# Zeroing the first tiles of the dense scatter target on the Pool queue during preparation and the first update

A Trainium2 kernel in raw Bass, reviewed for correctness before it was run.

## The reference

~~~python
import numpy as np
import jax
import jax.numpy as jnp
def _softmax(x, axis=-1):
    return jax.nn.softmax(x, axis=axis)
def _gelu(x):
    return jax.nn.gelu(x, approximate=True)
def _silu(x):
    return jax.nn.silu(x)
def _sigmoid(x):
    return jax.nn.sigmoid(x)
def _layernorm(x, axis=-1, eps=1e-05):
    m = jnp.mean(x, axis=axis, keepdims=True)
    v = jnp.var(x, axis=axis, keepdims=True)
    return (x - m) / jnp.sqrt(v + eps)
def _scatter_add(tgt, idx, src, axis=0):
    return tgt.at[idx].add(src)
def _segment_sum(src, seg, n):
    return jax.ops.segment_sum(src, seg, n)
kernel_name = 'mk_gnn_preln_d4_gnn_r8_65e676'
def setup_inputs(seed: int=0):
    np.random.seed(seed)
    _w = jnp.asarray
    def _rec_inputs():
        import jax
        import jax.numpy as jnp
        _gk = jax.random.key(seed)
        x = -0.0001006 + 1 * jax.random.normal(jax.random.fold_in(_gk, 1), (12500, 48), jnp.float32)
        _s = jax.random.randint(jax.random.fold_in(_gk, 2), (200000,), 0, 12500, jnp.int32)
        _d = jax.random.randint(jax.random.fold_in(_gk, 3), (200000,), 0, 12500, jnp.int32)
        _loop = jnp.arange(12500, dtype=jnp.int32)
        src = jnp.concatenate([_s, _d, _loop])
        dst = jnp.concatenate([_d, _s, _loop])
        _o = jnp.argsort(dst, stable=True)
        src = src[_o]
        dst = dst[_o]
        edge_attr_48 = -4.21973e-05 + 0.999841 * jax.random.normal(jax.random.fold_in(_gk, 12), (412500, 48), jnp.float32)
        edge_weight = jax.random.uniform(jax.random.fold_in(_gk, 14), (412500,), jnp.float32, 0.0, 0.999998)
        return (x, src, dst, edge_attr_48, edge_weight)
    x, src, dst, edge_attr_48, edge_weight = _rec_inputs()
    def _L0_gnn_setup():
        import jax, jax.numpy as jnp
        import numpy as np
        N_NODES = 12500
        N_EDGES = 200000
        D_IN = 48
        D_OUT = 48
        key = jax.random.key(seed)
        k1, k2, k3, k4, k5 = jax.random.split(key, 5)
        x = jax.random.normal(k1, (N_NODES, D_IN), dtype=jnp.float32)
        init_range = np.sqrt(6.0 / (D_IN + D_OUT)).astype(np.float32)
        w = jax.random.uniform(k2, (D_IN, D_OUT), dtype=jnp.float32, minval=-init_range, maxval=init_range)
        b = jnp.zeros((D_OUT,), dtype=jnp.float32)
        edge_src = jax.random.randint(k3, (N_EDGES,), 0, N_NODES, dtype=jnp.int32)
        edge_dst = jax.random.randint(k4, (N_EDGES,), 0, N_NODES, dtype=jnp.int32)
        adj_vals = jax.random.uniform(k5, (N_EDGES,), dtype=jnp.float32)
        return {'x': x, 'w': w, 'b': b, 'edge_src': edge_src, 'edge_dst': edge_dst, 'adj_vals': adj_vals}
    _L0_gnn_all = _L0_gnn_setup()
    _L0_gnn_in = {k: v for k, v in _L0_gnn_all.items() if k in ('w', 'b')}
    del _L0_gnn_all
    def _L1_gnn_setup():
        import jax, jax.numpy as jnp
        import numpy as np
        NUM_NODES = 12500
        key = jax.random.key(seed)
        k1, k2, k3 = jax.random.split(key, 3)
        x = jax.random.normal(k1, (NUM_NODES, 48), dtype=jnp.float32)
        edge_index = jax.random.randint(k2, (2, 200000), 0, NUM_NODES, dtype=jnp.int64)
        edge_weight = jax.random.uniform(k3, (200000,), dtype=jnp.float32)
        return {'x': x, 'edge_index': edge_index, 'edge_weight': edge_weight}
    _L1_gnn_all = _L1_gnn_setup()
    _L1_gnn_in = {k: v for k, v in _L1_gnn_all.items() if k in ()}
    del _L1_gnn_all
    def _L2_gnn_setup():
        import jax, jax.numpy as jnp
        import numpy as np
        N_NODES = 12500
        N_EDGES = 200000
        D_FEAT = 48
        K = 2
        def _spmm(edge_weight, edge_src, edge_dst, x):
            msgs = edge_weight[:, None] * x[edge_src]
            return jax.ops.segment_sum(msgs, edge_dst, num_segments=N_NODES)
        key = jax.random.key(seed)
        k1, k2, k3, k4 = jax.random.split(key, 4)
        x = jax.random.normal(k1, (N_NODES, D_FEAT), dtype=jnp.float32)
        edge_weight = jax.random.uniform(k2, (N_EDGES,), dtype=jnp.float32)
        edge_src = jax.random.randint(k3, (N_EDGES,), 0, N_NODES, dtype=jnp.int32)
        edge_dst = jax.random.randint(k4, (N_EDGES,), 0, N_NODES, dtype=jnp.int32)
        return {'x': x, 'edge_weight': edge_weight, 'edge_src': edge_src, 'edge_dst': edge_dst}
    _L2_gnn_all = _L2_gnn_setup()
    _L2_gnn_in = {k: v for k, v in _L2_gnn_all.items() if k in ()}
    del _L2_gnn_all
    def _L3_gnn_setup():
        import jax, jax.numpy as jnp
        import numpy as np
        N_NODES = 12500
        N_EDGES = 200000
        D_FEAT = 48
        key = jax.random.key(seed)
        k1, k2, k3, k4 = jax.random.split(key, 4)
        node_feat = jax.random.normal(k1, (N_NODES, D_FEAT), dtype=jnp.float32)
        edge_feat = jax.random.normal(k2, (N_EDGES, D_FEAT), dtype=jnp.float32)
        src = jax.random.randint(k3, (N_EDGES,), 0, N_NODES, dtype=jnp.int32)
        dst = jax.random.randint(k4, (N_EDGES,), 0, N_NODES, dtype=jnp.int32)
        eps = jnp.zeros((1,), dtype=jnp.float32)
        return {'node_feat': node_feat, 'edge_feat': edge_feat, 'src': src, 'dst': dst, 'eps': eps}
    _L3_gnn_all = _L3_gnn_setup()
    _L3_gnn_in = {k: v for k, v in _L3_gnn_all.items() if k in ('eps',)}
    del _L3_gnn_all
    return {'x': x, 'src': src, 'dst': dst, 'edge_attr_48': edge_attr_48, 'edge_weight': edge_weight, 'L0_gnn_w': _L0_gnn_in['w'], 'L0_gnn_b': _L0_gnn_in['b'], 'L3_gnn_eps': _L3_gnn_in['eps']}
def reference(x, src, dst, edge_attr_48, edge_weight, L0_gnn_w, L0_gnn_b, L3_gnn_eps):
    import jax
    import jax.numpy as jnp
    def _L0_gnn_ref(x, w, b, edge_src, edge_dst, adj_vals):
        import jax, jax.numpy as jnp
        import numpy as np
        N_NODES = 12500
        N_EDGES = 200000
        D_IN = 48
        D_OUT = 48
        xw = jnp.matmul(x, w)
        msgs = adj_vals[:, None] * xw[edge_src]
        agg = jax.ops.segment_sum(msgs, edge_dst, num_segments=N_NODES)
        return jax.nn.relu(agg + b)
    def _L1_gnn_ref(x, edge_index, edge_weight):
        import jax, jax.numpy as jnp
        import numpy as np
        NUM_NODES = 12500
        src, dst = (edge_index[0], edge_index[1])
        msgs = x[src] * edge_weight[:, None]
        out = jax.ops.segment_sum(msgs, dst, num_segments=NUM_NODES)
        return out
    def _L2_gnn_ref(x, edge_weight, edge_src, edge_dst):
        import jax, jax.numpy as jnp
        import numpy as np
        N_NODES = 12500
        N_EDGES = 200000
        D_FEAT = 48
        K = 2
        def _spmm(edge_weight, edge_src, edge_dst, x):
            msgs = edge_weight[:, None] * x[edge_src]
            return jax.ops.segment_sum(msgs, edge_dst, num_segments=N_NODES)
        for _ in range(K):
            x = _spmm(edge_weight, edge_src, edge_dst, x)
        return x
    def _L3_gnn_ref(node_feat, edge_feat, src, dst, eps):
        import jax, jax.numpy as jnp
        import numpy as np
        N_NODES = 12500
        N_EDGES = 200000
        D_FEAT = 48
        m = jax.nn.relu(node_feat[src] + edge_feat)
        neigh = jax.ops.segment_sum(m, dst, num_segments=N_NODES)
        return (1.0 + eps[0]) * node_feat + neigh
    edge_index = jnp.stack([src, dst])
    h = jnp.maximum(_layernorm(x, axis=-1), 0.0)
    x = x + _L0_gnn_ref(h, L0_gnn_w, L0_gnn_b, src, dst, edge_weight)
    h = jnp.maximum(_layernorm(x, axis=-1), 0.0)
    x = x + _L1_gnn_ref(h, edge_index, edge_weight)
    h = jnp.maximum(_layernorm(x, axis=-1), 0.0)
    x = x + _L2_gnn_ref(h, edge_weight, src, dst)
    h = jnp.maximum(_layernorm(x, axis=-1), 0.0)
    x = x + _L3_gnn_ref(h, edge_attr_48, src, dst, L3_gnn_eps)
    return x
_drawn_inputs = setup_inputs
def setup_inputs(seed=0):
    import zlib
    import numpy as np
    out = dict(_drawn_inputs(seed))
    spreads = {'L0_gnn_b': (0.0, 0.355)}
    factors = {'edge_attr_48': 4.413}
    for name, (base, spread) in spreads.items():
        noise = np.random.default_rng([zlib.crc32(name.encode()), seed]).standard_normal(out[name].shape)
        drawn = base * np.exp(spread * noise) if base else spread * noise
        out[name] = jnp.asarray(drawn.astype(out[name].dtype))
    for name, factor in factors.items():
        out[name] = (out[name] * factor).astype(out[name].dtype)
    return out
~~~

## The kernel before

This version passed the check below.

Parts that the change does not touch are left out, as marked.

~~~python
import concourse.bass as bass
from concourse import mybir
from contextlib import ExitStack
def gnn_kernel(nc, x, src, dst, edge_attr, edge_weight, weight, bias, eps, out):
    fp32, int32, int16 = mybir.dt.float32, mybir.dt.int32, mybir.dt.int16
    ALU, ACT, AX = mybir.AluOpType, mybir.ActivationFunctionType, mybir.AxisListType
    N, D = x.shape
    E = src.shape[0]
    P = 128
    CHUNKS = 8
    SUPER = CHUNKS * P
    WINDOW_BITS = 6
    WINDOW = 1 << WINDOW_BITS
    RING = 4
    ROUNDS = -(-E // (SUPER * RING))
    S = ROUNDS * RING
    FULL, REST = divmod(E, SUPER)
    REST_P, REST_J = divmod(REST, CHUNKS)
    GROUPS = -(-S // P)
    HALF = CHUNKS // 2
    LOW_BITS = 3
    LOW = 1 << LOW_BITS
    PIECES = 14
    T = PIECES * LOW
    Q = -(-N // T)
    NP = Q * T
    LAST_P, LAST_T = divmod(N, T)
    LAST_P16 = LAST_P // 16 * 16
    ACC = NP + WINDOW
    PER_BANK = 512 // D
    LN_EPS = 1e-5
    NEVER = -1.0e38
    DENSE_GROUPS = 2
    WIDE = 224
    TILES = 18
    FIRST_ROUND = DENSE_GROUPS * P // RING
    MIDDLES = [(2 * g + 1) * P * SUPER * N // (2 * E) for g in range(DENSE_GROUPS)]
    START = [max(0, m - TILES * WIDE // 2) for m in MIDDLES]
    APART = 127
    PIECE = WIDE * LOW
    SLOTS = 7
    EVEN_BITS = (PIECE & -PIECE).bit_length() - 1
    SOURCE_LINES = Q * PIECES
    assert S // RING - FIRST_ROUND > DENSE_GROUPS * TILES and PIECES % SLOTS == 0
    assert TILES * SOURCE_LINES * (PIECE >> EVEN_BITS) < 1 << 24
    assert E > DENSE_GROUPS * P * SUPER + APART
    FILLS = 7
    h_dram = nc.dram_tensor("h_rows", [NP, D], fp32).ap()
    h_tiles = h_dram.rearrange("(p t) d -> p t d", t=T)
    dense = [nc.dram_tensor(f"dense{g}", [TILES * SOURCE_LINES * PIECE, 1], fp32).ap()
             for g in range(DENSE_GROUPS)]
    dense_fills = [m.rearrange("(t p a f) o -> t a p (f o)", t=TILES, p=Q, a=FILLS) for m in dense]
    dense_pieces = [m.rearrange("(t p b f) o -> t b p (f o)", t=TILES, p=Q, b=PIECES) for m in dense]
    ctx = ExitStack()
    with ctx:
        def sb(name, shape, dt=fp32):
            return ctx.enter_context(nc.sbuf_tensor(name, shape, dt))
        edge_w = sb("edge_w", [P, S, CHUNKS])
        edge_ends = sb("edge_ends", [P, S, 2, CHUNKS], int16)
        place = sb("place", [P, DENSE_GROUPS, P, CHUNKS], int32)
        place_w = sb("place_w", [P, DENSE_GROUPS, P, CHUNKS])
        base_row = sb("base_row", [1, S], int32)
        verdict = sb("verdict", [1, 4 * GROUPS])
        sorted_enough = sb("sorted_enough", [1, 1], int32)
        span_max = sb("span_max", [1, 1], int32)
        iota = sb("iota", [P, WINDOW])
        ident = sb("ident", [P, P])
        w_sb = sb("w_sb", [D, D])
        bias_sb = sb("bias_sb", [P, D])
        eps_sb = sb("eps_sb", [P, 1])
        x_sb = sb("x_sb", [Q, T, D])
        h_sb = sb("h_sb", [Q, T, D])
        acc = sb("acc", [D, ACC])
        iota_now = sb("iota_now", [P, WINDOW])
        base_now = sb("base_now", [1, S], int32)
        arena = sb("arena", [P, SLOTS * PIECE])
        scratch = arena[0:Q, 0:T * D].rearrange("p (t d) -> p t d", d=D)
        pieces = arena[:, :].rearrange("p (b f) -> p b f", b=SLOTS)
        features = arena[:, 0:RING * CHUNKS * D].rearrange("p (r j d) -> p r j d", r=RING, j=CHUNKS)
        def sem(name):
            return ctx.enter_context(nc.semaphore(name))
        banks = [ctx.enter_context(nc.psum_tensor(f"bank{i}", [P, 512], fp32)) for i in range(8)]
        def group_rows(g):
            n = min(P, S - g * P)
            return n, max(0, min(n, FULL - g * P))
        def prepare():
            LONG = SUPER + P
            cut = [0]
            def part(n, dt=fp32, rows=P):
                cut[0] += n
                return arena[0:rows, cut[0] - n:cut[0]].bitcast(dt)
            raw_src, raw_dst = part(SUPER, int32), part(LONG, int32)
            flat_dst, flat_w, flat_src = part(LONG), part(SUPER), part(SUPER)
            line, low, high = part(SUPER, int32), part(SUPER, int32), part(SUPER, int32)
            apart, over = part(SUPER), part(SUPER)
            iota_int = part(WINDOW, int32)
            base_float, span_row, order_row = part(S, rows=1), part(S, rows=1), part(S, rows=1)
            ends = part(4)
            assert cut[0] <= SLOTS * PIECE
            turned = [banks[i][:, 0:HALF * P].rearrange("p (j s) -> p j s", j=HALF) for i in range(2)]
            turned_ends = banks[2][:, 0:3 * P].rearrange("p (i s) -> p i s", i=3)
            const_ready, pool_step = sem("const_ready"), sem("pool_step")
            raw_loaded, w_loaded = sem("raw_loaded"), sem("w_loaded")
            ends_padded, w_padded, w_used = sem("ends_padded"), sem("w_padded"), sem("w_used")
            flat_ready, dve_step = sem("flat_ready"), sem("dve_step")
            turned_ready, turned_used = sem("turned_ready"), [sem("turned_used0"), sem("turned_used1")]
            ends_turned, ends_used, raw_used = sem("ends_turned"), sem("ends_used"), sem("raw_used")
            x_pad_set, x_loaded, small_loaded = sem("x_pad_set"), sem("x_loaded"), sem("small_loaded")
            assert group_rows(GROUPS - 1)[1] < group_rows(GROUPS - 1)[0] <= P < S and DENSE_GROUPS < GROUPS
            def w_loads(g):
                return 16 * sum((full > 0) + (full < n and REST > 0)
                                for n, full in map(group_rows, range(g + 1)))
            with nc.Block() as block:
                @block.gpsimd
                def _(pool):
                    pool.memset(x_sb[:, :, :], 0.0).then_inc(x_pad_set, 1)
                    pool.iota(iota_int, pattern=[[1, WINDOW]], base=0, channel_multiplier=0)\
                        .then_inc(pool_step, 1)
                    pool.memset(ident[:, :], 0.0).then_inc(pool_step, 1)
                    pool.wait_ge(pool_step, 2)
                    pool.tensor_copy(iota[:, :], iota_int).then_inc(const_ready, 1)
                    pool.affine_select(out=ident[:, :], in_=ident[:, :], compare_op=ALU.not_equal,
                                       fill=1.0, base=0, pattern=[[-1, P]], channel_multiplier=1)\
                        .then_inc(const_ready, 1)
                    pool.memset(acc[:, :], 0.0).then_inc(const_ready, 1)
                    pool.wait_ge(raw_used, GROUPS - 1)
                    pool.memset(raw_src, 0)
                    pool.memset(raw_dst, N - 1).then_inc(ends_padded, 1)
                    pool.wait_ge(turned_ready, 6 * (GROUPS - 1) - 2)
                    pool.memset(flat_w, 0.0).then_inc(w_padded, 1)
                @block.sync
                def _(sp):
                    for g in range(GROUPS):
                        n, full = group_rows(g)
                        e0 = g * P * SUPER
                        if full < n:
                            sp.wait_ge(ends_padded, 1)
                        elif g > 0:
                            sp.wait_ge(raw_used, g)
                        for a, rows_in, loaded in ((dst, raw_dst, raw_loaded), (src, raw_src, raw_loaded),
                                                   (edge_weight, flat_w, w_loaded)):
                            if rows_in is raw_src and g < DENSE_GROUPS:
                                sp.dma_start(raw_dst[:, SUPER:LONG], dst[e0 + SUPER:e0 + SUPER + P * SUPER]
                                             .rearrange("(s e) -> s e", e=SUPER)[:, 0:P])\
                                    .then_inc(raw_loaded, 16)
                            if rows_in is flat_w and g > 0:
                                if full < n:
                                    sp.wait_ge(w_padded, 1)
                                else:
                                    sp.wait_ge(w_used, g)
                                    sp.wait_ge(turned_ready, 6 * g - 2)
                            if full:
                                sp.dma_start(rows_in[0:full, 0:SUPER], a[e0:e0 + full * SUPER]
                                             .rearrange("(s e) -> s e", e=SUPER)).then_inc(loaded, 16)
                            if full < n and REST:
                                sp.dma_start(rows_in[full:full + 1, 0:REST], a[FULL * SUPER:E]
                                             .rearrange("(s e) -> s e", s=1)).then_inc(loaded, 16)
                @block.scalar
                def _(act):
# ... lines 160 to 168 left out
                    act.dma_start(x_sb[LAST_P:LAST_P + 1, 0:LAST_T, :], x[LAST_P * T:N, :]
                                  .rearrange("(p t) d -> p t d", p=1)).then_inc(x_loaded, 16)
                    for g in range(GROUPS):
                        n, _full = group_rows(g)
                        s0, s1 = g * P, g * P + n
# ... lines 174 to 181 left out
                def _(pe):
                    pe.wait_ge(const_ready, 3)
                    for g in range(GROUPS):
                        n, _full = group_rows(g)
                        pe.wait_ge(flat_ready, g + 1)
# ... lines 187 to 203 left out
                def _(dve):
# ... lines 205 to 210 left out
                    loads = 0
                    for g in range(GROUPS):
                        n, full = group_rows(g)
                        if g > 0:
                            dve.wait_ge(turned_ready, 6 * g)
                        loads += 2 * ((full > 0) + (full < n and REST > 0)) + (g < DENSE_GROUPS)
                        dve.wait_ge(raw_loaded, 16 * loads)
                        width = LONG if g < DENSE_GROUPS else SUPER
                        step(dve.tensor_copy(flat_src[0:n, :], raw_src[0:n, :]))
                        step(dve.tensor_copy(flat_dst[0:n, 0:width], raw_dst[0:n, 0:width]))
                        if g < DENSE_GROUPS:
                            step(dve.tensor_tensor(apart, flat_dst[:, 1:SUPER + 1], flat_dst[:, 0:SUPER],
                                                   ALU.subtract))
# ... lines 224 to 229 left out
                        step(dve.tensor_scalar(flat_dst[0:n, 0:SUPER], flat_dst[0:n, 0:SUPER],
                                               ends[0:n, 0:1], None, ALU.subtract))
                        dve.tensor_reduce(ends[0:n, 1:2], flat_dst[0:n, 0:SUPER], AX.X, ALU.max)\
                            .then_inc(flat_ready, 1)
                        if g < DENSE_GROUPS:
                            ints = raw_dst[:, 0:SUPER]
                            step(dve.tensor_scalar(ints, ints, -float(START[g]), None, ALU.add))
# ... lines 237 to 241 left out
                            step(dve.tensor_scalar(high, raw_src, LOW_BITS, None, ALU.logical_shift_right))
                            step(dve.scalar_tensor_tensor(line, line, float(SOURCE_LINES), high,
                                                          ALU.mult, ALU.add))
                            step(dve.tensor_scalar(line, line, float(PIECE >> EVEN_BITS), None, ALU.mult))
                            step(dve.tensor_scalar(line, line, EVEN_BITS, None, ALU.logical_shift_left))
                            step(dve.tensor_scalar(low, raw_src, LOW - 1, None, ALU.bitwise_and))
                            step(dve.scalar_tensor_tensor(low, over, float(LOW), low, ALU.mult, ALU.add))
                            step(dve.tensor_tensor(line, line, low, ALU.add))
                        dve.sem_inc(raw_used, 1)
                        if g < DENSE_GROUPS:
                            dve.wait_ge(w_loaded, w_loads(g))
                            def by_place(table):
# ... lines 254 to 256 left out
                            step(dve.tensor_copy(place_w[:, g, :, :].rearrange("p m q -> p q m"),
                                                 by_place(flat_w)))
                        dve.sem_inc(w_used, 1)
                        dve.wait_ge(ends_turned, g + 1)
                        s0, s1 = g * P, g * P + n
# ... lines 262 to 270 left out
                    step(dve.tensor_copy(base_row[:, :], base_float))
                    step(dve.tensor_reduce(span_max[0:1, 0:1], span_row, AX.X, ALU.max))
                    step(dve.memset(verdict[:, :], 0.0))
                    step(dve.tensor_reduce(verdict[:, 0:1], span_row, AX.X, ALU.max))
                    step(dve.tensor_scalar(verdict[:, 0:1], verdict[:, 0:1], -1.0, WINDOW - 1.0,
                                           ALU.mult, ALU.add))
                    step(dve.tensor_tensor(span_row, span_row, base_float, ALU.add))
                    for g in range(DENSE_GROUPS):
                        of_group = slice(g * P, g * P + P)
                        order, least, most = (verdict[:, 1 + 3 * g + i:2 + 3 * g + i] for i in range(3))
                        step(dve.tensor_reduce(order, order_row[:, of_group], AX.X, ALU.min))
                        step(dve.tensor_reduce(least, base_float[:, of_group], AX.X, ALU.min))
                        step(dve.tensor_scalar(least, least, -float(START[g]), None, ALU.add))
                        step(dve.tensor_reduce(most, span_row[:, of_group], AX.X, ALU.max))
                        step(dve.tensor_scalar(most, most, -1.0, START[g] + TILES * WIDE - 1.0,
                                               ALU.mult, ALU.add))
                    step(dve.tensor_reduce(order_row[:, 0:1], verdict[:, :], AX.X, ALU.min))
                    step(dve.tensor_scalar(sorted_enough[:, :], order_row[:, 0:1], 0.0, None, ALU.is_ge))
        stats = arena[0:Q, T * D:T * (D + 3)].rearrange("p (k t) -> p k t", k=3)
        acc_turned, acc_used, up_step = sem("acc_turned"), sem("acc_used"), sem("up_step")
        centred, squared = sem("centred"), sem("squared")
        var_ready, std_ready = sem("var_ready"), sem("std_ready")
        rows_ready, rows_stored = sem("rows_ready"), sem("rows_stored")
        in_update = [acc_turned, acc_used, up_step, centred, squared, var_ready, std_ready, rows_ready,
                     rows_stored]
        def update(kind, first=False):
            PARTS = 2
            cuts = [T * i // PARTS for i in range(PARTS + 1)]
            tiles = [(t, min(t + PER_BANK, cuts[i + 1])) for i in range(PARTS)
                     for t in range(cuts[i], cuts[i + 1], PER_BANK)]
            norm = kind != "hop" and kind != "last"
            with nc.Block() as block:
                if not first:
                    @block.tensor
                    def _(pe):
                        for i, (t0, t1) in enumerate(tiles):
                            if i >= 4:
                                pe.wait_ge(acc_used, i - 3)
                            for t in range(t0, t1):
                                turned = banks[4 + i % 4][0:Q, (t - t0) * D:(t - t0 + 1) * D]
                                column = acc[:, t:t + (Q - 1) * T + 1:T]
                                if kind == "project":
                                    last = pe.matmul(turned, column, w_sb[:, :], start=True, stop=True)
                                else:
                                    last = pe.transpose(turned, column, ident[0:D, 0:D])
                            last.then_inc(acc_turned, 1)
                if kind != "last":
                    @block.gpsimd
                    def _(pool):
                        pool.tensor_copy(iota_now[:, :], iota[:, :])
                        pool.tensor_copy(base_now[:, :], base_row[:, :])
                        if not first:
                            pool.wait_ge(acc_turned, len(tiles))
                            pool.memset(acc[:, :], 0.0)
                @block.vector
                def _(dve):
                    steps = [0]
                    def step(instruction):
                        steps[0] += 1
                        instruction.then_inc(up_step, 1)
                        dve.wait_ge(up_step, steps[0])
                    if kind == "last":
                        step(dve.tensor_scalar(eps_sb[:, :], eps_sb[:, :], 1.0, None, ALU.add))
                        step(dve.scalar_tensor_tensor(x_sb[:, :, :], h_sb[:, :, :], eps_sb[0:Q, 0:1],
                                                      x_sb[:, :, :], ALU.mult, ALU.add))
                    i = 0
                    for part in range(PARTS):
                        c0, c1 = cuts[part], cuts[part + 1]
                        while not first and i < len(tiles) and tiles[i][0] < c1:
                            t0, t1 = tiles[i]
                            new = banks[4 + i % 4][0:Q, 0:(t1 - t0) * D].rearrange("p (t d) -> p t d", d=D)
                            xs = x_sb[:, t0:t1, :]
                            dve.wait_ge(acc_turned, i + 1)
                            if kind == "project":
                                step(dve.tensor_tensor(scratch[:, t0:t1, :], new, bias_sb[0:Q, :].unsqueeze(1)
                                                       .to_broadcast([Q, t1 - t0, D]), ALU.add))
                                dve.sem_inc(acc_used, 1)
                                step(dve.scalar_tensor_tensor(xs, scratch[:, t0:t1, :], 0.0, xs,
                                                              ALU.max, ALU.add))
                            elif kind == "hop":
                                step(dve.tensor_copy(h_sb[:, t0:t1, :], new))
# ... lines 352 to 366 left out
                    if norm:
# ... lines 368 to 373 left out
                        for part in range(PARTS):
# ... lines 375 to 379 left out
                            dve.scalar_tensor_tensor(hs, hs, 0.0, inverse.unsqueeze(2)
                                                     .to_broadcast([Q, c1 - c0, D]),
                                                     ALU.max, ALU.mult).then_inc(rows_ready, 1)
                if norm:
                    @block.scalar
# ... lines 385 to 418 left out
        SELECTS = 2
        select = sb("select", [P, SELECTS, CHUNKS, WINDOW])
        idx_staged, dst_staged = sem("idx_staged"), sem("dst_staged")
        gathered = [sem(f"gathered{r}") for r in range(RING)]
        selected, multiplied, added = sem("selected"), sem("multiplied"), sem("added")
        features_loaded = [sem(f"features_loaded{r}") for r in range(RING)]
        summed, messages_ready = sem("summed"), sem("messages_ready")
        pad_set, begun, part_loaded = sem("pad_set"), sem("begun"), sem("part_loaded")
        in_round = [idx_staged, dst_staged, *gathered, selected, multiplied, added, *features_loaded,
                    summed, messages_ready, pad_set, begun, part_loaded]
        def stage_edges(act, i, r, first):
            s = bass.ds(i * RING + (first + r), 1)
            act.activation(src_idx[:, r, :], edge_ends[:, s, 1, :].rearrange("p s j -> p (s j)"),
                           ACT.Copy).then_inc(idx_staged, 1)
            act.activation(dst_w[:, r, 0, :], edge_ends[:, s, 0, :].rearrange("p s j -> p (s j)"),
                           ACT.Copy).then_inc(dst_staged, 1)
            act.activation(dst_w[:, r, 1, :], edge_w[:, s, :].rearrange("p s j -> p (s j)"),
                           ACT.Copy).then_inc(dst_staged, 1)
        def stage_next(act, i, r, first):
            act.wait_ge(gathered[r], i * (16 * CHUNKS) + 16 * CHUNKS)
            act.wait_ge(selected, i * RING + (r + 1))
            stage_edges(act, i + 1, r, first)
        def gather(pool, i, r):
            pool.wait_ge(idx_staged, i * RING + (r + 1))
            pool.wait_ge(multiplied, i * RING + (r + 1))
            pool.sem_inc(begun, 1)
            for j in range(CHUNKS):
# ... lines 446 to 448 left out
                ).then_inc(gathered[r], 16)
        def select_destinations(dve, i, r, weighted=True):
            dve.wait_ge(dst_staged, i * (2 * RING) + 2 * (r + 1))
            dve.wait_ge(multiplied, i * RING + (RING - SELECTS + r + 1))
# ... lines 453 to 458 left out
        def multiply(pe, i, r, features_too=False):
# ... lines 460 to 468 left out
            last.then_inc(multiplied, 1)
        def add_window(dve, i, r, first, before=None):
            dve.wait_ge(multiplied, i * RING + (RING + r + 1))
            base = dve.value_load(base_now[0:1, bass.ds(i * RING + (first + r), 1)], min_val=0, max_val=NP)
# ... lines 473 to 477 left out
        def edge_sum(with_features=False):
            with nc.Fori(0, (widest >> WINDOW_BITS) + 1):
# ... lines 480 to 548 left out
                with nc.Block() as block:
                    @block.vector
                    def _(dve):
                        dve.tensor_scalar(iota_now[:, :], iota_now[:, :], float(WINDOW), None, ALU.add)
                        dve.tensor_scalar(base_now[:, :], base_now[:, :], float(WINDOW), float(NP),
                                          ALU.add, ALU.min)
                    @block.gpsimd
                    def _(pool):
                        pool.dma_reset(range(gathered[0].num, gathered[-1].num + 1))
                        for signal in in_round:
                            pool.sem_clear(signal)
        piece_loaded = [sem(f"piece_loaded{b}") for b in range(SLOTS)]
        piece_used, block_added = sem("piece_used"), sem("block_added")
        in_dense = [*piece_loaded, piece_used, block_added]
        LOADS = PIECES // SLOTS
# ... lines 564 to 567 left out
        def multiply_block(pe, u, b0, b1):
            if b0 == 0:
                pe.wait_ge(block_added, u * 2 + 2)
            for b in range(b0, b1):
                pe.wait_ge(piece_loaded[b % SLOTS], u * (16 * LOADS) + 16 * (b // SLOTS + 1))
                piece = pieces[0:Q, b % SLOTS, :].rearrange("p (n l) -> p l n", l=LOW)
                for l in range(LOW):
                    half = 64 * (l % 2)
                    last = pe.matmul(banks[4][half:half + D, 0:WIDE], h_sb[:, b * LOW + l, :], piece[:, l, :],
                                     start=(b == 0 and l < 2), stop=(b == PIECES - 1 and l >= LOW - 2))
                last.then_inc(piece_used, 1)
        def add_block(dve, u, column, before=None):
            part = acc[:, bass.ds(column, WIDE)]
            dve.wait_ge(piece_used, u * PIECES + (SLOTS + PIECES))
            if before is not None:
# ... lines 583 to 620 left out
        GATHER_ROUNDS = ROUNDS - FIRST_ROUND
        FIRST = FIRST_ROUND * RING
        def dense_sum():
            BLOCKS = DENSE_GROUPS * TILES
            with nc.Block() as block:
                @block.gpsimd
                def _(pool):
                    with pool.Fori(0, GATHER_ROUNDS) as i:
                        for r in range(RING):
                            gather(pool, i, r)
                @block.sync
                def _(sp):
                    for g in range(DENSE_GROUPS):
                        with sp.Fori(g * TILES, (g + 1) * TILES) as u:
                            load_block(sp, u, dense_pieces[g][bass.ds(u - g * TILES, 1), :, :, :]
                                       .rearrange("t b p f -> (t b) p f"))
                @block.scalar
                def _(act):
                    for r in range(RING):
                        stage_edges(act, 0, r, FIRST)
                    with act.Fori(0, GATHER_ROUNDS - 1) as i:
                        for r in range(RING):
                            stage_next(act, i, r, FIRST)
                @block.tensor
                def _(pe):
                    slots_start_free(nc.tensor)
                    with pe.Fori(0, BLOCKS) as i:
                        multiply_both(pe, i, i)
                    with pe.Fori(BLOCKS, GATHER_ROUNDS) as i:
                        for r in range(RING):
                            multiply(pe, i, r)
                @block.vector
                def _(dve):
                    slots_start_free(nc.vector)
                    for g in range(DENSE_GROUPS):
                        with dve.Fori(g * TILES, (g + 1) * TILES) as i:
                            add_both(dve, i, i, i * WIDE + (START[g] - g * TILES * WIDE))
                    with dve.Fori(BLOCKS, GATHER_ROUNDS) as i:
                        add_windows(dve, i)
            clear_dense()
        STAGE_M = 4
        STAGES = 2
        place_now = sb("place_now", [P, STAGES, STAGE_M, CHUNKS], int32)
        place_w_now = sb("place_w_now", [P, STAGES, STAGE_M, CHUNKS])
        scattered = [sem(f"scattered{q}") for q in range(CHUNKS)]
        zero_set, zero_stored = sem("zero_set"), [sem(f"zero_stored{a}") for a in range(FILLS)]
        place_staged = sem("place_staged")
        in_build = [zero_set, *zero_stored, place_staged]
        STEPS = P // STAGE_M
        all_places = place[:, :, :, :].rearrange("p g m q -> p (g m q)")
        all_place_w = place_w[:, :, :, :].rearrange("p g m q -> p (g m q)")
        def scatter_step(pool, i2, k, g, first=False):
            pool.wait_ge(place_staged, i2 * (2 * 2) + (2 * k + 2))
            for m in range(STAGE_M):
                for q0 in (0, CHUNKS // 2):
                    if not (first and k == 0 and m == 0):
                        for q in range(q0, q0 + CHUNKS // 2):
                            pool.wait_ge(scattered[q], i2 * (32 * STAGE_M) + 16 * (STAGE_M * k + m))
                    pool.sem_inc(begun, 1)
                    for q in range(q0, q0 + CHUNKS // 2):
                        pool.indirect_dma_start(
                            dense[g][:, :], bass.IndirectOffsetOnAxis(ap=place_now[:, k, m, q:q + 1], axis=0),
                            place_w_now[:, k, m, q:q + 1], None, compute_op=ALU.add,
                        ).then_inc(scattered[q], 16)
        def stage_places(dve, i2, k, first=False):
            if not first:
                for q in range(CHUNKS):
                    dve.wait_ge(scattered[q], i2 * (32 * STAGE_M) + 16 * STAGE_M * (k - 1))
            width = STAGE_M * CHUNKS
            now = bass.ds(i2 * (2 * width) + k * width, width)
            dve.tensor_scalar(place_now[:, k, :, :].rearrange("p m q -> p (m q)"), all_places[:, now], 0,
                              None, ALU.bitwise_or).then_inc(place_staged, 1)
            dve.tensor_copy(place_w_now[:, k, :, :].rearrange("p m q -> p (m q)"), all_place_w[:, now])\
                .then_inc(place_staged, 1)
        def building_sum():
            HALF_STEPS = STEPS // STAGES
            FILL = PIECES * PIECE // FILLS
            ALL_ZERO = 16 * TILES
            BESIDE = TILES
            AFTER = DENSE_GROUPS * TILES - BESIDE
            BEFORE = GATHER_ROUNDS - AFTER
            assert HALF_STEPS <= TILES and BEFORE > 0 and DENSE_GROUPS == 2
            with nc.Block() as block:
                @block.gpsimd
                def _(pool):
                    with pool.Fori(0, BEFORE) as i:
                        for r in range(RING):
                            gather(pool, i, r)
                    for stored in zero_stored:
                        pool.wait_ge(stored, ALL_ZERO)
                    scatter_step(pool, 0, 0, 0, first=True)
                    scatter_step(pool, 0, 1, 0, first=True)
                    with pool.Fori(1, HALF_STEPS) as i2:
                        for k in range(STAGES):
                            scatter_step(pool, i2, k, 0)
                    for stored in zero_stored:
                        pool.wait_ge(stored, 2 * ALL_ZERO)
                    with pool.Fori(HALF_STEPS, 2 * HALF_STEPS) as i2:
                        for k in range(STAGES):
                            scatter_step(pool, i2, k, 1)
                    with pool.Fori(BEFORE, GATHER_ROUNDS) as i:
                        for r in range(RING):
                            gather(pool, i, r)
                @block.sync
                def _(sp):
                    sp.wait_ge(zero_set, 1)
                    def fill(u, target, first=False):
                        for a in range(FILLS):
                            if a >= 2:
                                sp.wait_ge(zero_stored[a - 2], u * 16 + 16)
                            elif not first:
                                sp.wait_ge(zero_stored[a - 2], u * 16)
                            sp.dma_start(target[a, :, :], arena[0:Q, 0:FILL]).then_inc(zero_stored[a], 16)
                    fill(0, dense_fills[0][0, :, :, :], first=True)
                    for g in range(DENSE_GROUPS):
                        with sp.Fori(max(1, g * TILES), (g + 1) * TILES) as u:
                            fill(u, dense_fills[g][bass.ds(u - g * TILES, 1), :, :, :]
                                 .rearrange("t a p f -> (t a) p f"))
                    for stored in zero_stored:
                        sp.wait_ge(stored, ALL_ZERO * DENSE_GROUPS)
                    for g in range(DENSE_GROUPS):
                        for q in range(CHUNKS):
                            sp.wait_ge(scattered[q], 16 * P * (g + 1))
                        with sp.Fori(g * TILES, (g + 1) * TILES) as u:
                            load_block(sp, u, dense_pieces[g][bass.ds(u - g * TILES, 1), :, :, :]
                                       .rearrange("t b p f -> (t b) p f"))
                @block.scalar
                def _(act):
                    for r in range(RING):
                        stage_edges(act, 0, r, FIRST)
                    with act.Fori(0, GATHER_ROUNDS - 1) as i:
                        for r in range(RING):
                            stage_next(act, i, r, FIRST)
                @block.tensor
                def _(pe):
                    slots_start_free(nc.tensor)
                    with pe.Fori(0, BEFORE) as i:
                        for r in range(RING):
                            multiply(pe, i, r)
                    with pe.Fori(0, BESIDE) as u:
                        multiply_block(pe, u, 0, PIECES)
                    with pe.Fori(BEFORE, GATHER_ROUNDS) as i:
                        multiply_both(pe, i, i - (BEFORE - BESIDE))
                @block.vector
                def _(dve):
                    dve.memset(arena[0:Q, 0:FILL], 0.0).then_inc(zero_set, 1)
                    slots_start_free(nc.vector)
                    with dve.Fori(0, BEFORE) as i:
                        add_windows(dve, i)
                    stage_places(dve, 0, 0, first=True)
                    stage_places(dve, 0, 1, first=True)
                    with dve.Fori(1, HALF_STEPS) as i2:
                        for k in range(STAGES):
                            stage_places(dve, i2, k)
                    with dve.Fori(0, HALF_STEPS) as u:
                        for k in range(STAGES):
                            stage_places(dve, u + HALF_STEPS, k)
                        add_block(dve, u, u * WIDE + START[0], before=(added, BEFORE * RING + RING))
                    with dve.Fori(HALF_STEPS, BESIDE) as u:
                        add_block(dve, u, u * WIDE + START[0])
                    late = BEFORE - BESIDE
                    with dve.Fori(BEFORE, GATHER_ROUNDS) as i:
                        add_both(dve, i, i - late, i * WIDE + (START[1] - (TILES + late) * WIDE))
            clear_dense(scattered)
            with nc.Block() as block:
# ... lines 786 to 796 left out
        use_dense = nc.values_load(sorted_enough[0:1, 0:1], min_val=0, max_val=1)
        update("first", first=True)
        weighted_sum(building_sum)
        update("project")
# ... lines 801 to 805 left out
        update("add")
        edge_sum(with_features=True)
        update("last")
def kernel(x, src, dst, edge_attr_48, edge_weight, L0_gnn_w, L0_gnn_b, L3_gnn_eps):
# ... lines 810 to 817 left out
    aps = [nc.dram_tensor(name, a.shape, mybir.dt.from_np(a.dtype), kind="ExternalInput").ap()
           for name, a in arrays.items()]
    out = nc.dram_tensor("out", x.shape, mybir.dt.float32, kind="ExternalOutput").ap()
# ... lines 821 to 824 left out
~~~

## The change

The dense adjacency blocks in DRAM must be zero before the accumulating scatters run, and zeroing them competes with gathers inside `building_sum`. The change zeroes the first `EARLY = 3` tiles of `dense[0]` beforehand, with Pool DMAs that copy the already cleared accumulator `acc` to DRAM. These DMAs run during `prepare` and the first `update`, at most two at a time. The fills in `building_sum` then start at tile 3, and their semaphore thresholds are lowered to match.

~~~diff
--- before.py
+++ after.py
@@ -44,13 +44,17 @@
     assert S // RING - FIRST_ROUND > DENSE_GROUPS * TILES and PIECES % SLOTS == 0
     assert TILES * SOURCE_LINES * (PIECE >> EVEN_BITS) < 1 << 24
     assert E > DENSE_GROUPS * P * SUPER + APART
     FILLS = 7
+    EARLY = 3
+    FILL_P = 32
+    assert TILES > EARLY and SOURCE_LINES * PIECE == FILLS * FILL_P * NP
     h_dram = nc.dram_tensor("h_rows", [NP, D], fp32).ap()
     h_tiles = h_dram.rearrange("(p t) d -> p t d", t=T)
     dense = [nc.dram_tensor(f"dense{g}", [TILES * SOURCE_LINES * PIECE, 1], fp32).ap()
              for g in range(DENSE_GROUPS)]
     dense_fills = [m.rearrange("(t p a f) o -> t a p (f o)", t=TILES, p=Q, a=FILLS) for m in dense]
+    early_fills = dense[0].rearrange("(t a p f) o -> t a p (f o)", t=TILES, a=FILLS, p=FILL_P)
     dense_pieces = [m.rearrange("(t p b f) o -> t b p (f o)", t=TILES, p=Q, b=PIECES) for m in dense]
     ctx = ExitStack()
     with ctx:
         def sb(name, shape, dt=fp32):
@@ -79,8 +83,15 @@
         features = arena[:, 0:RING * CHUNKS * D].rearrange("p (r j d) -> p r j d", r=RING, j=CHUNKS)
         def sem(name):
             return ctx.enter_context(nc.semaphore(name))
         banks = [ctx.enter_context(nc.psum_tensor(f"bank{i}", [P, 512], fp32)) for i in range(8)]
+        early_zeroed = sem("early_zeroed")
+        def fill_early(pool, block):
+            for i in range(block * FILLS, (block + 1) * FILLS):
+                if i >= 2:
+                    pool.wait_ge(early_zeroed, 16 * (i - 1))
+                pool.dma_start(early_fills[block, i % FILLS, :, :], acc[0:FILL_P, 0:NP])\
+                    .then_inc(early_zeroed, 16)
         def group_rows(g):
             n = min(P, S - g * P)
             return n, max(0, min(n, FULL - g * P))
         def prepare():
@@ -122,13 +133,17 @@
                     pool.affine_select(out=ident[:, :], in_=ident[:, :], compare_op=ALU.not_equal,
                                        fill=1.0, base=0, pattern=[[-1, P]], channel_multiplier=1)\
                         .then_inc(const_ready, 1)
                     pool.memset(acc[:, :], 0.0).then_inc(const_ready, 1)
+                    pool.wait_ge(const_ready, 3)
+                    fill_early(pool, 0)
                     pool.wait_ge(raw_used, GROUPS - 1)
                     pool.memset(raw_src, 0)
                     pool.memset(raw_dst, N - 1).then_inc(ends_padded, 1)
                     pool.wait_ge(turned_ready, 6 * (GROUPS - 1) - 2)
+                    pool.wait_ge(w_used, GROUPS - 1)
                     pool.memset(flat_w, 0.0).then_inc(w_padded, 1)
+                    fill_early(pool, 1)
                 @block.sync
                 def _(sp):
                     for g in range(GROUPS):
                         n, full = group_rows(g)
@@ -318,8 +333,12 @@
                     @block.gpsimd
                     def _(pool):
                         pool.tensor_copy(iota_now[:, :], iota[:, :])
                         pool.tensor_copy(base_now[:, :], base_row[:, :])
+                        if first:
+                            for early in range(2, EARLY):
+                                fill_early(pool, early)
+                            pool.wait_ge(early_zeroed, 16 * FILLS * EARLY)
                         if not first:
                             pool.wait_ge(acc_turned, len(tiles))
                             pool.memset(acc[:, :], 0.0)
                 @block.vector
@@ -694,9 +713,9 @@
                 .then_inc(place_staged, 1)
         def building_sum():
             HALF_STEPS = STEPS // STAGES
             FILL = PIECES * PIECE // FILLS
-            ALL_ZERO = 16 * TILES
+            ALL_ZERO = [16 * ((g + 1) * TILES - EARLY) for g in range(DENSE_GROUPS)]
             BESIDE = TILES
             AFTER = DENSE_GROUPS * TILES - BESIDE
             BEFORE = GATHER_ROUNDS - AFTER
             assert HALF_STEPS <= TILES and BEFORE > 0 and DENSE_GROUPS == 2
@@ -706,16 +725,16 @@
                     with pool.Fori(0, BEFORE) as i:
                         for r in range(RING):
                             gather(pool, i, r)
                     for stored in zero_stored:
-                        pool.wait_ge(stored, ALL_ZERO)
+                        pool.wait_ge(stored, ALL_ZERO[0])
                     scatter_step(pool, 0, 0, 0, first=True)
                     scatter_step(pool, 0, 1, 0, first=True)
                     with pool.Fori(1, HALF_STEPS) as i2:
                         for k in range(STAGES):
                             scatter_step(pool, i2, k, 0)
                     for stored in zero_stored:
-                        pool.wait_ge(stored, 2 * ALL_ZERO)
+                        pool.wait_ge(stored, ALL_ZERO[1])
                     with pool.Fori(HALF_STEPS, 2 * HALF_STEPS) as i2:
                         for k in range(STAGES):
                             scatter_step(pool, i2, k, 1)
                     with pool.Fori(BEFORE, GATHER_ROUNDS) as i:
@@ -726,19 +745,19 @@
                     sp.wait_ge(zero_set, 1)
                     def fill(u, target, first=False):
                         for a in range(FILLS):
                             if a >= 2:
-                                sp.wait_ge(zero_stored[a - 2], u * 16 + 16)
+                                sp.wait_ge(zero_stored[a - 2], u * 16 + (16 - 16 * EARLY))
                             elif not first:
-                                sp.wait_ge(zero_stored[a - 2], u * 16)
+                                sp.wait_ge(zero_stored[a - 2], u * 16 - 16 * EARLY)
                             sp.dma_start(target[a, :, :], arena[0:Q, 0:FILL]).then_inc(zero_stored[a], 16)
-                    fill(0, dense_fills[0][0, :, :, :], first=True)
+                    fill(EARLY, dense_fills[0][EARLY, :, :, :], first=True)
                     for g in range(DENSE_GROUPS):
-                        with sp.Fori(max(1, g * TILES), (g + 1) * TILES) as u:
+                        with sp.Fori(max(EARLY + 1, g * TILES), (g + 1) * TILES) as u:
                             fill(u, dense_fills[g][bass.ds(u - g * TILES, 1), :, :, :]
                                  .rearrange("t a p f -> (t a) p f"))
                     for stored in zero_stored:
-                        sp.wait_ge(stored, ALL_ZERO * DENSE_GROUPS)
+                        sp.wait_ge(stored, ALL_ZERO[-1])
                     for g in range(DENSE_GROUPS):
                         for q in range(CHUNKS):
                             sp.wait_ge(scattered[q], 16 * P * (g + 1))
                         with sp.Fori(g * TILES, (g + 1) * TILES) as u:
~~~

## The check

The check is the build for the chip, then a run in the instruction-level simulator with its race detector on. The run must end, and the outputs must be finite and agree with the reference within bounds. The ways it can end:

A. it passes
B. a data race: two accesses to the same memory (SBUF, PSUM or DRAM) that nothing orders, a PSUM bank conflict among them
C. a semaphore race: a wait that different increments can meet, or an increment or clear that is not ordered with a wait and can change what the wait sees
D. deadlock or hang: instructions wait on each other for ever, whether the build finds the cycle, the simulator stops, or the run times out
E. NaN or inf turns up in an output or on the way
F. wrong values: finite, but they differ from the reference by more than the check allows
G. a read of memory that was never written or still holds another tile's data, or an access out of bounds
H. the build refuses the kernel: no space, an operand or instruction that the hardware rules do not allow, or a check of the builder such as low-precision accumulation
I. the chip stops the program with an error

## The review, before the run

**Sizes.** N = 12500 and E = 412500 give T = Q = 112, NP = 12544, S = 404 and GROUPS = 4. One dense tile is 1568 × 1792 = 2809856 floats, equal to 7 × 32 × 12544, so the new assert holds. `early_fills[block, a]` is [32, 12544], matching `acc[0:FILL_P, 0:NP]`. `acc` has 48 partitions and 12608 columns. A row is 50176 bytes. Blocks 0, 1 and 2 cover exactly tiles 0 to 2.

**Source contents.** `acc` is cleared by the Pool memset that makes the third increment of `const_ready`. `pool.wait_ge(const_ready, 3)` orders that memset before the DMAs. Nothing writes `acc` in the rest of `prepare`, and the first update skips its memset under `if not first`. Safe.

**End of the early fills.** There are 21 DMAs, so the total is 336. `pool.wait_ge(early_zeroed, 16 * FILLS * EARLY)` waits for all of it before the update block ends. The later DVE writes of `acc` and the scatters into `dense[0]` are therefore ordered. No data race is visible there.

**Counts in `building_sum`.** Each `zero_stored[a]` receives 15 completions by the end of group 0 (u = 3 to 17) and 33 by the end of group 1. `ALL_ZERO` is [240, 528], which matches. At u = 3 the wait for a ≥ 2 is 48 − 32 = 16. At u = 4 the wait for a < 2 is 64 − 48 = 16. Both match the first fill. Before another DMA is issued on a given `zero_stored[a]`, the previous one on it has been waited for in full. These waits stay unambiguous.

**Pool order in `prepare`.** The new `pool.wait_ge(w_used, GROUPS - 1)` needs 3. DVE reaches that after group 2, whose work does not depend on `ends_padded` or `w_padded`. SP takes group 3 after the Pool memsets. `fill_early(pool, 0)` only delays Pool. There is no cycle.

**Semaphore lifetime.** `early_zeroed` is used in one prepare and one first update and needs no clear. `gathered` is still allocated as one run, so the `dma_reset` range stays contiguous.

**The doubtful place: `fill_early`.** Every DMA increments the one semaphore `early_zeroed`, and the throttle is `pool.wait_ge(early_zeroed, 16 * (i - 1))`. Before DMA 2 is issued, DMAs 0 and 1 are both in flight and the wait asks for 16. The 16 can be all of DMA 0, all of DMA 1, or eight engine completions from each.

Before DMA 3 the wait asks for 32, with up to 48 outstanding. The same slack recurs on later trips, in the second and third blocks. The threshold always lies one DMA below the number issued, so it names no particular DMA.

The Trainium skill's DMA page says that two DMAs in flight on one semaphore let such a wait pass before the earlier one has landed, and asks for one semaphore per in-flight slot. Pool issue order does not order completions.

The zeros would still be right, because this wait is only a throttle and the final 336 is a full total. A detector of ambiguous semaphore waits does not need a wrong value, however.

The neighbouring code avoids the pattern. The fill in `building_sum` has the same lag of two but uses seven `zero_stored` semaphores, and the scatters use one `scattered[q]` per column. Where several DMAs share a semaphore, as with `gathered[r]`, the visible waits ask for the whole count. Here a ring of semaphores, or a wait for all issued DMAs, would be needed.

The remaining doubt is whether the simulator treats transfers on one Pool queue as completing in order, which would let this pass.

**Numerics.** The values written are unchanged: zeros go to the same bytes.

A 0.25, B 0.05, C 0.62, D 0.03, E 0.01, F 0.01, G 0.01, H 0.02, I 0.00

Forecast: C

## The result

The version failed with a semaphore race.

~~~text
SemaphoreRace: Pool (I-65) waits for semaphore $100 early_zeroed >= 16, which can be met by Pool (I-62) (incremented it to 16) and also by Pool (I-63) (incremented it to 32): on hardware the wait may pass after either.
~~~

## The repair

A later version passed the same check. Against the failing version:

~~~diff
--- before.py
+++ after.py
@@ -78,25 +78,25 @@
         iota_now = sb("iota_now", [P, WINDOW])
         base_now = sb("base_now", [1, S], int32)
         arena = sb("arena", [P, SLOTS * PIECE])
         scratch = arena[0:Q, 0:T * D].rearrange("p (t d) -> p t d", d=D)
         pieces = arena[:, :].rearrange("p (b f) -> p b f", b=SLOTS)
         features = arena[:, 0:RING * CHUNKS * D].rearrange("p (r j d) -> p r j d", r=RING, j=CHUNKS)
         def sem(name):
             return ctx.enter_context(nc.semaphore(name))
         banks = [ctx.enter_context(nc.psum_tensor(f"bank{i}", [P, 512], fp32)) for i in range(8)]
-        early_zeroed = sem("early_zeroed")
+        early_zeroed = [sem("early_zeroed0"), sem("early_zeroed1")]
         def fill_early(pool, block):
             for i in range(block * FILLS, (block + 1) * FILLS):
                 if i >= 2:
-                    pool.wait_ge(early_zeroed, 16 * (i - 1))
+                    pool.wait_ge(early_zeroed[i % 2], 16 * (i // 2))
                 pool.dma_start(early_fills[block, i % FILLS, :, :], acc[0:FILL_P, 0:NP])\
-                    .then_inc(early_zeroed, 16)
+                    .then_inc(early_zeroed[i % 2], 16)
         def group_rows(g):
             n = min(P, S - g * P)
             return n, max(0, min(n, FULL - g * P))
         def prepare():
             LONG = SUPER + P
             cut = [0]
             def part(n, dt=fp32, rows=P):
                 cut[0] += n
                 return arena[0:rows, cut[0] - n:cut[0]].bitcast(dt)
@@ -331,19 +331,20 @@
                             last.then_inc(acc_turned, 1)
                 if kind != "last":
                     @block.gpsimd
                     def _(pool):
                         pool.tensor_copy(iota_now[:, :], iota[:, :])
                         pool.tensor_copy(base_now[:, :], base_row[:, :])
                         if first:
                             for early in range(2, EARLY):
                                 fill_early(pool, early)
-                            pool.wait_ge(early_zeroed, 16 * FILLS * EARLY)
+                            for odd in range(2):
+                                pool.wait_ge(early_zeroed[odd], 16 * ((FILLS * EARLY + 1 - odd) // 2))
                         if not first:
                             pool.wait_ge(acc_turned, len(tiles))
                             pool.memset(acc[:, :], 0.0)
                 @block.vector
                 def _(dve):
                     steps = [0]
                     def step(instruction):
                         steps[0] += 1
                         instruction.then_inc(up_step, 1)
~~~

## Why

The fault is in `fill_early`. Every DMA in it ends with `.then_inc(early_zeroed, 16)`, and the throttle in front of each one from `i = 2` on is `pool.wait_ge(early_zeroed, 16 * (i - 1))`. The loop issues DMAs 0 and 1 with no wait, so both are in flight when Pool comes to `i = 2`. The wait there asks for 16 × (2 − 1) = 16.

The wait means "DMA 0 has landed". The semaphore cannot say that, because DMA 1 adds to the same count.

The message matches this trip by count. In `fill_early` the threshold 16 occurs only at `i = 2`, so the waiter, I-65, is that wait. I-62 brings the semaphore to 16 and I-63 brings it to 32, so they are DMAs 0 and 1. The tool's words are that the wait "can be met by Pool (I-62)" and "also by Pool (I-63)".

The same form recurs on later trips. When DMA i is about to be issued, the DMAs already issued will add 16·i in all, while the wait asks for 16·(i − 1). It is always one DMA short, so it names no particular DMA. Only the first of these waits was reported; what the checker would have said of the later ones was not run.

The repair splits the semaphore in two and picks one by `i % 2`. The wait becomes `pool.wait_ge(early_zeroed[i % 2], 16 * (i // 2))`. Before trip i, exactly `i // 2` earlier DMAs have used that semaphore: 0, 2, 4, … for even i and 1, 3, 5, … for odd i. The threshold is therefore the full count of everything issued on it, and it is met only when all of them have landed.

At `i = 2` the wait is 16 on semaphore 0, which DMA 0 alone can supply. DMA 1 may still be in flight on the other semaphore, so the depth of two is kept.

The change to the increment and the change to the wait belong together. The final wait had to follow the split. Of 21 DMAs, 11 are even and 10 are odd, and `16 * ((FILLS * EARLY + 1 - odd) // 2)` gives 176 and 160, which sum to the old 336. The old single wait for `16 * FILLS * EARLY` was a full total and not ambiguous in itself.

This cures the wait rather than only silencing the check: each wait now proves that a named DMA completed.

The rest of the change has nothing to do with the message. The `w_used` wait in `prepare`, the `ALL_ZERO` list, the shifted thresholds in `fill` and the `early_fills` view all stand unaltered in the version that passed.

The evidence does not settle whether two semaphores are the only cure. Keeping one semaphore and waiting for `16 * i` would also remove the ambiguity, at the price of one DMA in flight at a time after the first two (not run).

## On a chip

On a chip the wait could pass with DMA 0 unfinished: the Trainium skill's DMA page says that engine completions of a later DMA can fill the count when two DMAs in flight share a semaphore. In this kernel the code shows no wrong value from that, because the wait is only a throttle over zeros written to separate pieces from an unchanging source, and the last wait asks for all 336. More DMAs than intended could be in flight at once. The Trainium skill's page on debugging hangs lists too many descriptors on the Pool queue as a cause of hangs; nothing shown says whether this kernel could reach that.

## The review in hindsight

The review named the fault and the right letter. The deciding step was to compare each threshold in `fill_early` with what the issued DMAs could add: "The threshold always lies one DMA below the number issued, so it names no particular DMA." It also kept apart whether the data could go wrong and whether a checker of waits would object, so the harmless zeros did not lead it to a pass.

The doubt it left open, whether Pool transfers count as completing in order, which would let this pass, is answered by the message for this wait: in judging it, the race detector does not assume that DMA 0's increment lands before DMA 1's.

One slip does not affect the result. For DMA 3 the review says "with up to 48 outstanding". The 48 is the sum of what the three issued DMAs will ever add; 16 of it had already arrived for the previous wait to pass, so at most 32 were still to come.

Its suggested remedy, a ring of semaphores, is the shape of the repair.

## What to carry to other kernels

When several DMAs in flight share one semaphore, compare each wait's threshold with the sum that all the DMAs issued so far will add. If the threshold is smaller and earlier waits have not already proved it met, different completions can meet it, and the checker can report a race even where every value would come out right. To keep a depth of n, use n semaphores in turn and, before issuing on one again, wait on it for everything issued on it so far; recompute the final wait for each semaphore when the count does not divide evenly.
